# A change to a kernel

A Trainium2 kernel in Tile for eight cores. Each change is traced through the code before it is run; then its result is given, and at the end why.

## The inputs

From the reference program:

~~~python
kernel_name = 'mk_rec_standalone_d1_rec_r8_aebe8f'
_drawn_inputs = setup_float32
def setup_float32(seed: int=0):
    np.random.seed(seed)
    _w = jnp.asarray
    def _rec_inputs():
        import jax
        import jax.numpy as jnp
        _rk = jax.random.key(0)
        r_w_features = jax.random.uniform(jax.random.fold_in(_rk, 1), (1024, 5120), jnp.float32, 0.0, 1)
        r_b_features = jax.random.uniform(jax.random.fold_in(_rk, 2), (1024, 5120), jnp.float32, 0.0, 1)
        r_white_to_move = jax.random.uniform(jax.random.fold_in(_rk, 3), (1024, 1), jnp.float32, 0.0, 0.999707)
        return (r_w_features, r_b_features, r_white_to_move)
    r_w_features, r_b_features, r_white_to_move = _rec_inputs()
    def _L0_rec_setup():
        import jax, jax.numpy as jnp
        import numpy as np
        INPUT_LAYER_SIZE = 5120
        L1, L2, L3 = (256, 32, 32)
        key = jax.random.key(0)
        ks = jax.random.split(key, 12)
        B = 512
        w_features = jax.random.uniform(ks[0], (B, INPUT_LAYER_SIZE), dtype=jnp.float32)
        b_features = jax.random.uniform(ks[1], (B, INPUT_LAYER_SIZE), dtype=jnp.float32)
        white_to_move = jax.random.uniform(ks[2], (B, 1), dtype=jnp.float32)
        s_in = 1.0 / np.sqrt(INPUT_LAYER_SIZE)
        s1 = 1.0 / np.sqrt(2 * L1)
        s2 = 1.0 / np.sqrt(L2)
        s3 = 1.0 / np.sqrt(L3)
        W_in = jax.random.uniform(ks[3], (L1, INPUT_LAYER_SIZE), jnp.float32, -s_in, s_in)
        b_in = jax.random.uniform(ks[4], (L1,), jnp.float32, -s_in, s_in)
        W1 = jax.random.uniform(ks[5], (L2, 2 * L1), jnp.float32, -s1, s1)
        b1 = jax.random.uniform(ks[6], (L2,), jnp.float32, -s1, s1)
        W2 = jax.random.uniform(ks[7], (L3, L2), jnp.float32, -s2, s2)
        b2 = jax.random.uniform(ks[8], (L3,), jnp.float32, -s2, s2)
        W3 = jax.random.uniform(ks[9], (1, L3), jnp.float32, -s3, s3)
        b3 = jax.random.uniform(ks[10], (1,), jnp.float32, -s3, s3)
        return {'w_features': w_features, 'b_features': b_features, 'white_to_move': white_to_move, 'W_in': W_in, 'b_in': b_in, 'W1': W1, 'b1': b1, 'W2': W2, 'b2': b2, 'W3': W3, 'b3': b3}
    _L0_rec_all = _L0_rec_setup()
    _L0_rec_in = {k: v for k, v in _L0_rec_all.items() if k in ('W_in', 'b_in', 'W1', 'b1', 'W2', 'b2', 'W3', 'b3')}
    del _L0_rec_all
    return {'r_w_features': r_w_features, 'r_b_features': r_b_features, 'r_white_to_move': r_white_to_move, 'L0_rec_W_in': _L0_rec_in['W_in'], 'L0_rec_b_in': _L0_rec_in['b_in'], 'L0_rec_W1': _L0_rec_in['W1'], 'L0_rec_b1': _L0_rec_in['b1'], 'L0_rec_W2': _L0_rec_in['W2'], 'L0_rec_b2': _L0_rec_in['b2'], 'L0_rec_W3': _L0_rec_in['W3'], 'L0_rec_b3': _L0_rec_in['b3']}
def setup_float32(seed=0):
    import zlib
    import numpy as np
    out = dict(_drawn_inputs(seed))
    spreads = {}
    factors = {}
    for name, (base, spread) in spreads.items():
        noise = np.random.default_rng([zlib.crc32(name.encode()), seed]).standard_normal(out[name].shape)
        drawn = base * np.exp(spread * noise) if base else spread * noise
        out[name] = jnp.asarray(drawn.astype(out[name].dtype))
    for name, factor in factors.items():
        out[name] = (out[name] * factor).astype(out[name].dtype)
    return out
def setup_inputs():
    return {k: jnp.asarray(v).astype(jnp.bfloat16) for k, v in setup_float32(0).items()}
~~~

## The kernel

This version passes the check below.

~~~python
import concourse.bass as bass
import concourse.tile as tile
from concourse import mybir
from concourse.libnrt import (
    PhysicalAddress,
    get_dma_mask_from_physical,
    logical_to_physical_core_id,
)
from concourse.masks import make_identity
BF = mybir.dt.bfloat16
F32 = mybir.dt.float32
ALU = mybir.AluOpType
AF = mybir.ActivationFunctionType
POOL = mybir.EngineType.Pool
KG = ("core_b", "hbm")
PE = mybir.EngineType.PE
def input_shard_spec():
    return {
        "r_w_features": ("core_a", KG),
        "r_b_features": ("core_a", KG),
        "L0_rec_W_in": (None, KG),
    }
def _peer(arm, rank):
    first = arm.logical - arm.logical % 8
    return logical_to_physical_core_id(first + rank, arm.node_id_4 & 1, trn_type="TRN2")
def _pick(mask, taken, n):
    got = [e for e in range(16) if (mask >> e) & 1 and not (taken >> e) & 1][:n]
    assert len(got) == n
    return sum(1 << e for e in got)
def kernel(tc, ins, outs):
    nc = tc.nc
    feats = (ins["r_w_features"], ins["r_b_features"])
    W = ins["L0_rec_W_in"]
    t = ins["r_white_to_move"]
    out = outs[0]
    NB = 5
    NC = 8
    GROUPS = ((0, 1, 2), (3, 4), (5,), (6,))
    SEM = (0, 1, 2, 2)
    NG = 3
    QR = 16
    GR = [QR * len(cs) for cs in GROUPS]
    with (
        tc.sbuf_pool(name="sb", bufs=1) as sb,
        tc.psum_pool(name="acc", bufs=3) as acc,
        tc.psum_pool(name="ps", bufs=1) as ps,
        tc.manual_schedule(),
    ):
        def load(dst, src, eng=nc.sync):
            eng.dma_start(out=dst, in_=src.rearrange("r (a k) -> a r k", a=4))
        WN = [sb.tile([128, 1280], BF, name="WN0")] + [sb.tile([128, 640], BF, name=f"WN1{i}") for i in range(2)]
        FN = [[sb.tile([128, 640], BF, name=f"FN{c}_{x}") for x in range(2)] for c in range(NC)]
        WT = [sb.tile([128, NB, 128], F32, name=f"WT{h}") for h in range(2)]
        FT = [sb.tile([128, NB, 128], F32, name=f"FT{c}") for c in range(NC)]
        def load_w(h):
            if h == 0:
                load(WN[0][:], W[0:128])
            else:
                load(WN[1][:], W[128:192])
                load(WN[2][:], W[192:256])
        def load_f(c, eng=nc.sync, colours=(0, 1)):
            for x in colours:
                load(FN[c][x][:], feats[x][64 * c : 64 * c + 64], eng)
        load_w(0)
        load_f(0)
        load_w(1)
        load_f(1)
        load_f(2, colours=(0,))
        load_f(3, colours=(0,))
        for c in (4, 7, 5, 6):
            load_f(c)
        zer = sb.tile([128, 512], BF, name="zer")
        nc.vector.memset(zer[:], 0.0)
        ones = sb.tile([1, 256], BF, name="ones")
        nc.vector.memset(ones[:], 1.0)
        dump = sb.tile([1, 256], BF, name="dump")
        nc.scalar.activation(out=dump[:], in_=ones[:], func=AF.Copy)
        def warm(n):
            wps = acc.tile([128, 256], F32, name="pa")
            for i in range(n):
                nc.tensor.matmul(wps[:], zer[:, 0:128], zer[:, 0:256], start=True, stop=True)
        warm(13)
        rvL = [sb.tile([128, 4, 32], BF, name=f"rvL{i}") for i in range(2)]
        fin = sb.tile([1, 2, 512], BF, name="fin")
        hid = sb.tile([128, 4, 80], BF, name="hid")
        h2 = [hid[:, i] for i in range(2)]
        h3 = [hid[:, 2 + i] for i in range(2)]
        W1T = sb.tile([128, 4, 128], BF, name="W1T")
        W23 = sb.tile([128, 2, 128], BF, name="W23")
        W2T, W3T = W23[:, 0], W23[:, 1]
        nc.scalar.activation(out=W1T[:].rearrange("p m o -> p (m o)"), in_=zer[:], func=AF.Copy)
        nc.scalar.activation(out=W23[:].rearrange("p m o -> p (m o)"), in_=zer[:, 0:256], func=AF.Copy)
        nc.vector.memset(hid[:], 0.0)
        nc.vector.memset(hid[32:33], 1.0)
        nil = sb.tile([128, 96], BF, name="nil")
        nc.vector.memset(nil[:], 0.0)
        ident = sb.tile([128, 128], BF, name="ident")
        g = nc.gpsimd
        bin_ = sb.tile([128, 2], BF, name="bin")
        binr = sb.tile([1, 256], BF, name="binr")
        b1c = sb.tile([128, 1], BF, name="b1c")
        tcol = sb.tile([128, 1], BF, name="tcol")
        with nc.allow_non_contiguous_dma(reason="32 biases"):
            g.dma_start(out=binr[:], in_=ins["L0_rec_b_in"][:].unsqueeze(0))
            g.memset(b1c[:], 0.0)
            g.memset(tcol[:], 0.0)
            g.dma_start(out=b1c[0:32, :], in_=ins["L0_rec_b1"][:].unsqueeze(1))
        make_identity(nc, ident[:])
        g.memset(fin[:], 0.0)
        nident = sb.tile([128, 128], BF, name="nident")
        nc.scalar.activation(out=nident[:], in_=ident[:], func=AF.Copy, scale=-1.0)
        hident = sb.tile([128, 128], BF, name="hident")
        nc.scalar.activation(out=hident[:], in_=ident[:], func=AF.Copy, scale=0.5)
        b4 = sb.tile([128, 2], F32, name="b4")
        tN = sb.tile([128, 2], BF, name="tN")
        tNf = sb.tile([128, 2], F32, name="tNf")
        tO = sb.tile([128, 80], F32, name="tO")
        tO2 = sb.tile([128, 32], F32, name="tO2")
        W1N = sb.tile([32, 512], BF, name="W1N")
        late = sb.tile([1, 2], BF, name="late")
        W2N = sb.tile([32, 32], BF, name="W2N")
        rv = [sb.tile([128, 4, 4 * n], BF, name=f"rv{i}") for i, n in enumerate(GR[:2])]
        rvG = sb.tile([128, 2, 4, 4 * QR], BF, name="rvG")
        rv += [rvG[:, n] for n in range(2)]
        load_f(2, g, (1,))
        load_f(3, g, (1,))
        pid = g.partition_id()
        half = (pid // 4) * 512
        tN_row = half + 448
        tq = t[bass.ds(half + (pid % 4) * 16, 7 * 64), :].rearrange("(c r) o -> c r o", r=64)
        with nc.allow_non_contiguous_dma(reason="112 rows"):
            g.dma_start(out=tcol[0:112, :], in_=tq[:, 0:16, :])
        with nc.allow_non_contiguous_dma(reason="64 rows"):
            g.dma_start(
                out=tN[:],
                in_=t[bass.ds(tN_row, 64), :].rearrange("(i u) o -> o i u", u=2).to_broadcast([4, 32, 2]),
            )
        def small_loads():
            nc.sync.dma_start(out=W1N[:], in_=ins["L0_rec_W1"][:, :])
            nc.sync.dma_start(out=W2N[:], in_=ins["L0_rec_W2"][:, :])
            nc.sync.dma_start(out=W2T[32:33, 0:32], in_=ins["L0_rec_b2"][:].unsqueeze(0))
            with nc.allow_non_contiguous_dma(reason="32 weights"):
                nc.sync.dma_start(out=W3T[0:32, 0:1], in_=ins["L0_rec_W3"][:, :].rearrange("o k -> k o"))
            nc.sync.dma_start(out=W3T[32:33, 0:1], in_=ins["L0_rec_b3"][:].unsqueeze(0))
        small_loads()
        def tr_rows(dst, src, n=2):
            nc.vector.transpose(
                out=dst.rearrange("p b (i u) -> p u b i", u=n),
                in_=src.bitcast(F32).rearrange("p (u b j) -> p u b j", u=n, b=NB),
            )
        def tr_w(h):
            if h == 0:
                tr_rows(WT[0][:], WN[0][:], 4)
            else:
                for i in range(2):
                    tr_rows(WT[1][:, :, 64 * i : 64 * i + 64], WN[1 + i][:])
        def tr_f(c, colours=(0, 1)):
            for x in colours:
                tr_rows(FT[c][:, :, 64 * x : 64 * x + 64], FN[c][x][:])
        def bf_view(tile_):
            v = tile_[:].rearrange("p b r -> p (b r)").bitcast(BF)
            return v.rearrange("p (b r e) -> p b e r", b=NB, e=2)
        with tc.collective(
            replica_groups=[list(range(8))],
            shared_outs=[v[:] for v in rv[:2]] + [rvG[:]] + [v[:] for v in rvL] + [fin[:], nil[:]],
            sems=NG + 3,
        ) as cc:
            pa = {}
            fins = (fin[:, :, 0:320], fin[:, :, 320:512])
            def mm(c, h, colours=None):
                if (c, h) not in pa:
                    pa[c, h] = acc.tile([128, 256], F32, name="pa")
                wv, fv = bf_view(WT[h]), bf_view(FT[c])
                for cols in (slice(0, 128),) if colours is None else [slice(64 * x, 64 * x + 64) for x in colours]:
                    for k in range(2 * NB):
                        b, e = divmod(k, 2)
                        nc.tensor.matmul(pa[c, h][:, cols], wv[:, b, e], fv[:, b, e, cols], start=(k == 0), stop=(k == 2 * NB - 1))
            def engines(arm, r, dst, n, taken=0):
                return _pick(get_dma_mask_from_physical(_peer(arm, r), _peer(arm, dst)), taken, n)
            def to(arm, dst, mask, src, ap, sem):
                ph = PhysicalAddress.from_phys(_peer(arm, dst))
                return bass.RemoteDMATransfer(
                    dma_engine_mask=mask, srcs=[src], dsts=[bass.Dst(ap, rid=arm.pa.rid, pnc=ph.pnc, write_sem=sem.sem)]
                )
            def each_core(*sends):
                for arm in tc.SwitchCoreId([POOL], n=512):
                    for send in sends:
                        send(arm, arm.logical % 8)
            def send_group(gi):
                def send(arm, r):
                    A, me = divmod(r, 4)
                    taken, tr = 0, []
                    for d in range(4):
                        m = engines(arm, r, 4 * A + d, 4, taken)
                        taken |= m
                        src = E[gi][:, d].rearrange("p h x i -> p (h x i)")
                        tr.append(to(arm, 4 * A + d, m, src, rv[gi][:, me], cc.sems[SEM[gi]]))
                    cc.remote_dma_fused(tr)
                return send
            def got_groups(*gs):
                cc.wait_inc(cc.sems[SEM[gs[0]]], 16 * len(gs), acquire=[rvG[:] if gi > 1 else rv[gi][:] for gi in gs[:1]])
            def self_signals(*parts):
                def send(arm, r):
                    if r == 0:
                        return
                    me = PhysicalAddress.from_phys(_peer(arm, r)).pnc
                    m = engines(arm, r, r, 16)
                    for k in parts:
                        dst = bass.Dst(
                            nil[:, 16 * k + 16 : 16 * k + 32], rid=arm.pa.rid, pnc=me, write_sem=cc.sems[NG + 2].sem
                        )
                        cc.remote_dma_fused([bass.RemoteDMATransfer(dma_engine_mask=m, srcs=[nil[:, 0:16]], dsts=[dst])])
                return send
            def send_last(i):
                def send(arm, r):
                    A, me = divmod(r, 4)
                    taken, tr = 0, []
                    for d in range(4):
                        m = engines(arm, r, 4 * A + d, 4, taken)
                        taken |= m
                        tr.append(to(arm, 4 * A + d, m, EL[i][:, d], rvL[i][:, me], cc.sems[NG + i]))
                    cc.remote_dma_fused(tr)
                return send
            def got_last(i):
                cc.wait_inc(cc.sems[NG + i], 16, acquire=[rvL[i][:]])
            def send_y(i, y, chunks):
                def send(arm, r):
                    A, me = divmod(r, 4)
                    taken, tr = 0, []
                    for j, c in enumerate(chunks):
                        m = engines(arm, r, 0, 1, taken)
                        taken |= m
                        at = 64 * j + QR * me
                        tr.append(to(arm, 0, m, y[:, QR * j : QR * j + QR], fins[i][:, A, at : at + QR], cc.sems[NG + 2]))
                    cc.remote_dma_fused(tr)
                return send
            def got_y():
                cc.wait_inc(cc.sems[NG + 2], 8 * 8, acquire=[fin[:]])
            E = [sb.tile([128, 4, 2, 2, n], BF, name=f"E{i}") for i, n in enumerate(GR)]
            EL = [sb.tile([128, 4, 32], BF, name=f"EL{i}") for i in range(2)]
            def evac(c, h):
                if c == 7:
                    nc.scalar.activation(
                        out=EL[h][:].rearrange("p q (x i) -> p q x i", x=2),
                        in_=pa[c, h][:, 0:128].rearrange("p (x q i) -> p q x i", x=2, q=4),
                        func=AF.Copy,
                    )
                    return
                gi = [i for i, cs in enumerate(GROUPS) if c in cs][0]
                at = QR * GROUPS[gi].index(c)
                nc.scalar.activation(
                    out=E[gi][:, :, h, :, at : at + QR].rearrange("p q x i -> p x q i"),
                    in_=pa[c, h][:, 0:128].rearrange("p (x q i) -> p x q i", x=2, q=4),
                    func=AF.Identity,
                    bias=b4[:, h : h + 1],
                )
            NM = GR[2] + GR[3]
            NR = [GR[0] + GR[1], NM + QR]
            S0 = sb.tile([128, 4, NR[0]], F32, name="S0")
            S1 = [ps.tile([128, 2, NM], F32, name=f"S1{j}") for j in range(2)]
            S2 = ps.tile([128, 4, QR], F32, name="S2")
            s2 = [sb.tile([128, 2, 4 * GR[i]], F32, name=f"s2{i}") for i in range(2)]
            H1 = {}
            Y = [sb.tile([1, NR[i]], BF, name=f"y{i}") for i in range(2)]
            u0 = sb.tile([128, 2, NR[0]], F32, name="u0")
            d0 = sb.tile([128, 2, NR[0]], F32, name="d0")
            def sum0(i, eng, between=lambda: None):
                o = sum(GR[:i])
                eng.tensor_tensor(s2[i][:], rv[i][:, 0:2], rv[i][:, 2:4], ALU.add)
                between()
                s2v = s2[i][:].rearrange("p s (x i) -> p s x i", x=4)
                eng.tensor_tensor(S0[:, :, o : o + GR[i]], s2v[:, 0], s2v[:, 1], ALU.add)
            def diff0(i, eng):
                o = sum(GR[:i])
                r = slice(o, o + GR[i])
                Sv = S0[:].rearrange("p (h c) r -> p h c r", c=2)
                eng.tensor_tensor(d0[:, :, r], Sv[:, :, 0, r], Sv[:, :, 1, r], ALU.subtract)
            def mix0_scale():
                nc.vector.tensor_tensor(u0[:], d0[:], tO[:].unsqueeze(1).to_broadcast([128, 2, NR[0]]), ALU.mult)
            def reduce1():
                for j, wts in enumerate(((ident, nident), (hident, hident))):
                    o = S1[j][:].rearrange("p h (n i) -> p n h i", n=2)
                    for x in range(2):
                        for s in range(4):
                            v = rvG[:, :, s].rearrange("p n (h x i) -> p n h x i", h=2, x=2)[:, :, :, x]
                            nc.tensor.matmul(o, wts[x][:], v, start=(x == 0 and s == 0), stop=(x == 1 and s == 3))
            def bias2():
                nc.tensor.matmul(
                    S2[:].rearrange("p (x h) i -> p x h i", x=2),
                    ident[:],
                    bin_[:].unsqueeze(1).unsqueeze(3).to_broadcast([128, 2, 2, QR]),
                    start=True,
                    stop=False,
                )
            def reduce2(h):
                o = S2[:].rearrange("p (x h) i -> p h x i", x=2)[:, h]
                for s in range(4):
                    v = rvL[h][:, s].rearrange("p (x i) -> p x i", x=2)
                    nc.tensor.matmul(o, ident[:], v, start=False, stop=(h == 1 and s == 3))
            def clip2():
                nc.vector.tensor_scalar(
                    H1[1][:, :, NM:], S2[:], 0.0, 1.0, ALU.max, ALU.min
                )
            AM = [sb.tile([128, 4, n], BF, name=f"a{i}") for i, n in enumerate((NR[0], NM))]
            for i in range(2):
                H1[i] = sb.tile([128, 4, NR[i]], BF, name=f"h1{i}")
            u1 = sb.tile([128, 2, NM], F32, name="u1")
            def mix0_add():
                Sv = S0[:].rearrange("p (h c) r -> p h c r", c=2)
                nc.vector.tensor_tensor(AM[0][:, 0:2], Sv[:, :, 1], u0[:], ALU.add)
                nc.vector.tensor_tensor(AM[0][:, 2:4], Sv[:, :, 0], u0[:], ALU.subtract)
            def mix1_scale():
                nc.vector.tensor_tensor(u1[:], S1[0][:], tO2[:].unsqueeze(1).to_broadcast([128, 2, NM]), ALU.mult)
            def mix1_add():
                nc.vector.tensor_tensor(AM[1][:, 0:2], S1[1][:], u1[:], ALU.add)
                nc.vector.tensor_tensor(AM[1][:, 2:4], S1[1][:], u1[:], ALU.subtract)
            def clip1(i):
                nc.vector.tensor_scalar(H1[i][:, :, 0 : (NR[0], NM)[i]], AM[i][:], 0.0, 1.0, ALU.max, ALU.min)
            def l1_bias(i):
                nc.tensor.matmul(
                    PL[i][0][:, 0 : NR[i]], ident[:], b1c[:].to_broadcast([128, NR[i]]), start=True, stop=False
                )
            def l1(i):
                for m in range(4):
                    nc.tensor.matmul(PL[i][0][:, 0 : NR[i]], W1T[:, m], H1[i][:, m], start=False, stop=(m == 3))
            def clip(i, layer):
                n = NR[i]
                dst = (h2, h3)[layer - 1][i][0:32, 0:n]
                nc.vector.tensor_scalar(dst, PL[i][layer - 1][0:32, 0:n], 0.0, 1.0, ALU.max, ALU.min)
            def l2(i):
                nc.tensor.matmul(PL[i][1][:, 0 : NR[i]], W2T, h2[i][:, 0 : NR[i]], start=True, stop=True)
            def l3(i):
                nc.tensor.matmul(PL[i][2][:, 0 : NR[i]], W3T, h3[i][:, 0 : NR[i]], start=True, stop=True)
            def ycopy(i):
                src = PL[i][2][0:1, 0 : NR[i]]
                nc.scalar.activation(out=Y[i][:], in_=src, func=AF.Copy)
            def spread_t():
                wp = acc.tile([128, 256], F32, name="pa")[:, 0:112]
                nc.tensor.matmul(wp, tcol[:].to_broadcast([128, 128]), ident[:, 0:112], start=True, stop=True)
                nc.scalar.activation(out=tO[:], in_=wp[:, 0:80], func=AF.Copy)
                nc.scalar.activation(out=tO2[:], in_=wp[:, 80:112], func=AF.Copy, bias=-0.5)
            def small_transposes():
                wp = acc.tile([128, 256], F32, name="pa")[:, 0:128]
                for m in range(4):
                    nc.tensor.matmul(
                        wp[:, 32 * m : 32 * m + 32], W1N[:, 128 * m : 128 * m + 128], ident[0:32, 0:32], start=True, stop=True
                    )
                nc.scalar.activation(out=W1T[:, :, 0:32], in_=wp.rearrange("p (m o) -> p m o", m=4), func=AF.Copy)
            def add7(x):
                nc.vector.tensor_tensor(X7[x][:], FN[7][1 - x][:], p7[:], (ALU.add, ALU.subtract)[x])
            def tr7(x):
                tr_rows(FT[7][:, :, 64 * x : 64 * x + 64], X7[x][:])
            def scale7(u):
                k = slice(320 * u, 320 * u + 320)
                nc.scalar.activation(out=p7[:, k], in_=d7[:, k], func=AF.Copy, scale=tNf[:, u : u + 1])
            def bias_columns():
                wp = acc.tile([128, 256], F32, name="pa")[:, 0:2]
                for h in range(2):
                    nc.tensor.matmul(
                        wp[:, h : h + 1], binr[:, 128 * h : 128 * h + 128], ones[:, 0:1], start=True, stop=True
                    )
                nc.scalar.activation(out=bin_[:], in_=wp, func=AF.Copy)
                nc.scalar.activation(out=b4[:], in_=wp, func=AF.Copy, scale=0.25)
            d7 = sb.tile([128, 640], BF, name="d7")
            p7 = sb.tile([128, 640], BF, name="p7")
            X7 = [sb.tile([128, 640], BF, name=f"X7{x}") for x in range(2)]
            PLL = [ps.tile([128, 512], F32, name=f"PL{i}") for i in range(2)]
            PL = [[p[:, 128 * j : 128 * j + 128] for j in range(3)] for p in PLL]
            def chunk(c):
                for h in range(2):
                    mm(c, h)
                    evac(c, h)
            def by_colour(c):
                for x in range(2):
                    for h in range(2):
                        mm(c, h, (x,))
                for h in range(2):
                    evac(c, h)
            bias_columns()
            warm(4)
            for i in range(2):
                l1_bias(i)
            bias2()
            warm(2)
            tr_w(0)
            tr_f(0)
            tr_w(1)
            mm(0, 0, (0, 1))
            evac(0, 0)
            mm(0, 1)
            evac(0, 1)
            tr_f(1)
            by_colour(1)
            tr_f(2, (1, 0))
            each_core(self_signals(0, 1, 2))
            mm(2, 0, (1, 0))
            evac(2, 0)
            mm(2, 1)
            evac(2, 1)
            tr_f(3, (1, 0))
            nc.scalar.activation(out=tNf[:], in_=tN[:], func=AF.Copy)
            spread_t()
            chunk(3)
            tr_f(4)
            nc.vector.tensor_tensor(d7[:], FN[7][0][:], FN[7][1][:], ALU.subtract)
            tr_f(5)
            for h in range(2):
                mm(4, h)
                scale7(h)
                evac(4, h)
            nc.gpsimd.tensor_copy(late[:], FN[5][0][0:1, 0:2])
            each_core(send_group(0), send_group(1))
            got_groups(0)
            sum0(0, nc.gpsimd)
            diff0(0, nc.gpsimd)
            by_colour(5)
            tr_f(6, (0,))
            add7(0)
            tr_f(6, (1,))
            add7(1)
            tr7(0)
            tr7(1)
            by_colour(6)
            mm(7, 0, (0, 1))
            evac(7, 0)
            mm(7, 1)
            evac(7, 1)
            each_core(self_signals(3), send_group(2), send_group(3), send_last(0), send_last(1))
            small_transposes()
            got_groups(1)
            sum0(1, nc.vector, lambda: nc.vector.transpose(out=W2T[0:32, 0:32], in_=W2N[:]))
            diff0(1, nc.vector)
            mix0_scale()
            mix0_add()
            got_groups(2, 3)
            got_last(0)
            got_last(1)
            reduce1()
            mix1_scale()
            clip1(0)
            mix1_add()
            reduce2(0)
            reduce2(1)
            l1(0)
            clip2()
            clip1(1)
            l1(1)
            clip(0, 1)
            l2(0)
            clip(1, 1)
            l2(1)
            clip(0, 2)
            l3(0)
            ycopy(0)
            clip(1, 2)
            l3(1)
            ycopy(1)
            each_core(send_y(0, Y[0], GROUPS[0] + GROUPS[1]), send_y(1, Y[1], GROUPS[2] + GROUPS[3] + (7,)))
            got_y()
        nc.sync.dma_start(out=out[:, :].rearrange("(a r) o -> o a r", a=2), in_=fin[:])
~~~

## The check

Each version is built for the chip and then run in the instruction-level simulator with its race detector on. The run must end, and the outputs must be finite and agree with the reference within bounds. A version can fail by a data race, a semaphore race, a deadlock, NaN or inf, wrong values, a read of memory that it has not written, or a refusal by the build. The simulator fills memory that was never written with NaN and refuses most reads of bytes that still belong to an earlier tile. Tile gives a tile its slot at its first write; tiles of one tag take their slots in the order in which the code first writes them, while other ready work may be reordered; a deadlock over slots is found when the kernel is built.

## Change 1, to the kernel above

~~~diff
--- before.py
+++ after.py
@@ -85,10 +85,12 @@
         hid = sb.tile([128, 4, 80], BF, name="hid")
         h2 = [hid[:, i] for i in range(2)]
         h3 = [hid[:, 2 + i] for i in range(2)]
+        W1N = sb.tile([128, 512], BF, name="W1N")
         W1T = sb.tile([128, 4, 128], BF, name="W1T")
         W23 = sb.tile([128, 2, 128], BF, name="W23")
         W2T, W3T = W23[:, 0], W23[:, 1]
         nc.scalar.activation(out=W1T[:].rearrange("p m o -> p (m o)"), in_=zer[:], func=AF.Copy)
+        nc.scalar.activation(out=W1N[:], in_=zer[:], func=AF.Copy)
         nc.scalar.activation(out=W23[:].rearrange("p m o -> p (m o)"), in_=zer[:, 0:256], func=AF.Copy)
         nc.vector.memset(hid[:], 0.0)
         nc.vector.memset(hid[32:33], 1.0)
@@ -116,7 +118,6 @@
         tNf = sb.tile([128, 2], F32, name="tNf")
         tO = sb.tile([128, 80], F32, name="tO")
         tO2 = sb.tile([128, 32], F32, name="tO2")
-        W1N = sb.tile([32, 512], BF, name="W1N")
         late = sb.tile([1, 2], BF, name="late")
         W2N = sb.tile([32, 32], BF, name="W2N")
         rv = [sb.tile([128, 4, 4 * n], BF, name=f"rv{i}") for i, n in enumerate(GR[:2])]
@@ -136,7 +137,7 @@
                 in_=t[bass.ds(tN_row, 64), :].rearrange("(i u) o -> o i u", u=2).to_broadcast([4, 32, 2]),
             )
         def small_loads():
-            nc.sync.dma_start(out=W1N[:], in_=ins["L0_rec_W1"][:, :])
+            nc.sync.dma_start(out=W1N[0:32], in_=ins["L0_rec_W1"][:, :])
             nc.sync.dma_start(out=W2N[:], in_=ins["L0_rec_W2"][:, :])
             nc.sync.dma_start(out=W2T[32:33, 0:32], in_=ins["L0_rec_b2"][:].unsqueeze(0))
             with nc.allow_non_contiguous_dma(reason="32 weights"):
@@ -238,11 +239,11 @@
                 cc.wait_inc(cc.sems[NG + 2], 8 * 8, acquire=[fin[:]])
             E = [sb.tile([128, 4, 2, 2, n], BF, name=f"E{i}") for i, n in enumerate(GR)]
             EL = [sb.tile([128, 4, 32], BF, name=f"EL{i}") for i in range(2)]
-            def evac(c, h):
+            def evac(c, h, colours=slice(0, 2)):
                 if c == 7:
                     nc.scalar.activation(
-                        out=EL[h][:].rearrange("p q (x i) -> p q x i", x=2),
-                        in_=pa[c, h][:, 0:128].rearrange("p (x q i) -> p q x i", x=2, q=4),
+                        out=EL[h][:].rearrange("p q (x i) -> p q x i", x=2)[:, :, colours],
+                        in_=pa[c, h][:, 0:128].rearrange("p (x q i) -> p q x i", x=2, q=4)[:, :, colours],
                         func=AF.Copy,
                     )
                     return
@@ -270,11 +271,9 @@
                 between()
                 s2v = s2[i][:].rearrange("p s (x i) -> p s x i", x=4)
                 eng.tensor_tensor(S0[:, :, o : o + GR[i]], s2v[:, 0], s2v[:, 1], ALU.add)
-            def diff0(i, eng):
-                o = sum(GR[:i])
-                r = slice(o, o + GR[i])
+            def diff0():
                 Sv = S0[:].rearrange("p (h c) r -> p h c r", c=2)
-                eng.tensor_tensor(d0[:, :, r], Sv[:, :, 0, r], Sv[:, :, 1, r], ALU.subtract)
+                nc.vector.tensor_tensor(d0[:], Sv[:, :, 0], Sv[:, :, 1], ALU.subtract)
             def mix0_scale():
                 nc.vector.tensor_tensor(u0[:], d0[:], tO[:].unsqueeze(1).to_broadcast([128, 2, NR[0]]), ALU.mult)
             def reduce1():
@@ -305,10 +304,9 @@
             for i in range(2):
                 H1[i] = sb.tile([128, 4, NR[i]], BF, name=f"h1{i}")
             u1 = sb.tile([128, 2, NM], F32, name="u1")
-            def mix0_add():
+            def mix0_add(x):
                 Sv = S0[:].rearrange("p (h c) r -> p h c r", c=2)
-                nc.vector.tensor_tensor(AM[0][:, 0:2], Sv[:, :, 1], u0[:], ALU.add)
-                nc.vector.tensor_tensor(AM[0][:, 2:4], Sv[:, :, 0], u0[:], ALU.subtract)
+                nc.vector.tensor_tensor(AM[0][:, 2 * x : 2 * x + 2], Sv[:, :, 1 - x], u0[:], (ALU.add, ALU.subtract)[x])
             def mix1_scale():
                 nc.vector.tensor_tensor(u1[:], S1[0][:], tO2[:].unsqueeze(1).to_broadcast([128, 2, NM]), ALU.mult)
             def mix1_add():
@@ -343,7 +341,7 @@
                 wp = acc.tile([128, 256], F32, name="pa")[:, 0:128]
                 for m in range(4):
                     nc.tensor.matmul(
-                        wp[:, 32 * m : 32 * m + 32], W1N[:, 128 * m : 128 * m + 128], ident[0:32, 0:32], start=True, stop=True
+                        wp[:, 32 * m : 32 * m + 32], W1N[:, 128 * m : 128 * m + 128], ident[:, 0:32], start=True, stop=True
                     )
                 nc.scalar.activation(out=W1T[:, :, 0:32], in_=wp.rearrange("p (m o) -> p m o", m=4), func=AF.Copy)
             def add7(x):
@@ -409,11 +407,10 @@
                 scale7(h)
                 evac(4, h)
             nc.gpsimd.tensor_copy(late[:], FN[5][0][0:1, 0:2])
-            each_core(send_group(0), send_group(1))
+            by_colour(5)
+            each_core(send_group(0), send_group(1), send_group(2))
             got_groups(0)
             sum0(0, nc.gpsimd)
-            diff0(0, nc.gpsimd)
-            by_colour(5)
             tr_f(6, (0,))
             add7(0)
             tr_f(6, (1,))
@@ -423,27 +420,29 @@
             by_colour(6)
             mm(7, 0, (0, 1))
             evac(7, 0)
-            mm(7, 1)
-            evac(7, 1)
-            each_core(self_signals(3), send_group(2), send_group(3), send_last(0), send_last(1))
+            for x in range(2):
+                mm(7, 1, (x,))
+                evac(7, 1, slice(x, x + 1))
+            each_core(self_signals(3), send_group(3), send_last(0), send_last(1))
             small_transposes()
             got_groups(1)
             sum0(1, nc.vector, lambda: nc.vector.transpose(out=W2T[0:32, 0:32], in_=W2N[:]))
-            diff0(1, nc.vector)
+            diff0()
             mix0_scale()
-            mix0_add()
             got_groups(2, 3)
             got_last(0)
             got_last(1)
             reduce1()
+            mix0_add(0)
             mix1_scale()
+            mix0_add(1)
+            mix1_add()
             clip1(0)
-            mix1_add()
             reduce2(0)
             reduce2(1)
             l1(0)
+            clip1(1)
             clip2()
-            clip1(1)
             l1(1)
             clip(0, 1)
             l2(0)
~~~

### Trace

1. The diff, hunk by hunk.
- W1N grows from [32, 512] to [128, 512], moves up beside W1T, and gets a ScalarE zero fill from `zer`.
- The old `W1N` declaration goes, and its load now targets `W1N[0:32]` on the sync queue.
- `evac` gains `colours`, used only in the c == 7 branch (EL, PSUM tag "pa").
- `diff0` loses its arguments: one VectorE subtract over all of S0 into d0.
- `mix0_add` is split by x (AM[0]).
- `small_transposes` contracts over 128 rows with `ident[:, 0:32]`.
- `by_colour(5)` moves ahead of the first group send, which also takes group 2. The Pool diff0 goes.
- `mm(7, 1)` and its evacuation are split by colour, and the last send list drops group 2.
- The tail reorders mix0_add, mix1_add, clip1 and clip2.

2. W1N: who writes all 128 rows? `nc.scalar.activation(out=W1N[:], in_=zer[:], func=AF.Copy)` copies [128, 512] zeros, both shapes 512 wide, after `nc.vector.memset(zer[:], 0.0)`. The load `W1N[0:32]` comes later in code and overlaps that write, so Tile makes the DMA wait for ScalarE. Could that wait stall the loop of loads? It sits in `small_loads()`, behind the feature loads in code, and ScalarE's fill waits only on VectorE's memset. No circle. Space does not grow: a [32, 512] tile already reserved 1024 bytes on every partition.

3. Values of the transposes. For m = 0 the product is out[p, o] = sum over k of W1N[k, p] * ident[k, o], k = 0..127, o = 0..31. Only k = o contributes, giving W1N[o, p]; rows 32..127 are finite zeros and meet zeros in ident. For m = 3 it is W1N[o, 384 + p]. Stationary is 128 by 128, moving is 128 by 32, both bf16 from partition 0. The result equals the old K = 32 product, and the ScalarE copy into `W1T[:, :, 0:32]` is untouched.

4. The split of chunk 7. First trip: `mm(7, 1, (0,))` allocates pa[7, 1] and writes columns 0..63 with ten matmuls, start at k = 0, stop at k = 9. `evac(7, 1, slice(0, 1))` reads it. The view `p (x q i) -> p q x i` of 128 columns has x step 64, q step 16, i of 16; slicing `[:, :, 0:1]` gives [128, 4, 1, 16]. The output view of EL[1], [128, 4, 32] with x = 2, slices to the same shape. Second trip: columns 64..127 land in EL[1][:, q, 16:32]. Together all 32 elements per q are written, in the `(x i)` order that `reduce2` reads.

5. Does the second trip's matmul collide with the first trip's read in that bank? ScalarE reads columns 0..63 while PE would write 64..127 of one bank, and the Trainium skill's PSUM page says a different address in the same bank and quadrant still collides. Both accesses are to one Tile tensor, and Tile serialises a same-bank pair of two engines within a tensor. So the k = 0 matmul of x = 1 waits for the first evacuation. Its start flag clears the bits of the whole bank, not the data, and the x = 0 sum was already finished and read. No lost accumulation.

6. PSUM slots. Tag "pa" has bufs 3, and the other pool holds S10, S11, S2, PL0, PL1: 3 + 5 = 8 banks, unchanged. The order of first writes stays (4,0), (4,1), (5,0), (5,1), (6,0), (6,1), (7,0), (7,1), small_transposes. `by_colour` keeps two live; the third back is freed by its ScalarE evacuation, which waits on no Pool work. The slot after (7,1) needs (6,1)'s slot released, and its evac is earlier in code. No slot cycle.

7. Group 2 sent early. The Pool queue now holds the `late` copy, sends 0, 1, 2, then the work behind got_groups(0). Send 2 reads `E[2][:, d]`, both h halves written by `evac(5, h)`, now placed before the send in code. Those need FT[5] (VectorE), the FN[5] loads and b4; none waits for sum0(0). So send 2's data cannot wait on a peer's message. The destination rvG[:, 0] is in `shared_outs`, and no local instruction writes it; its first reader is reduce1, behind `got_groups(2, 3)`. Does an early arrival endanger it? No earlier use of rvG exists inside or before the collective.

8. Semaphore counts. Group 2 and group 3 both use sems[2]. Each receiver gets 4 senders times 4 engines = 16 per group, 32 in total, and got_groups(2, 3) waits for 16 * 2 = 32. Could group 3's increments stand in for group 2's? No: 32 is the sum of both, so neither can be missing. sems[0] and sems[1] still receive 16 and meet waits of 16. sems[5] on core 0 gets 8 cores times (5 + 3) = 64; on another core four self signals of 16 give 64. These lists are unchanged in total: parts 0, 1, 2 early and 3 late.

9. Send masks. In `send_group(2)`, `taken` starts at 0 and picks 4 engines for each of four destinations. It is the same function with the same arguments, only in another `SwitchCoreId`; of the two switches changed, the first holds three fused sends, the second four instead of five. The capacity of the remote queue is not in the printed lines; the second one's old list held more sends than either new one.

10. `diff0()`. GR is [48, 32, 16, 16], so NR[0] = 80. sum0(0) on Pool writes S0 columns 0..47; sum0(1) on VectorE writes 48..79. Both precede diff0 in code, so Tile gives VectorE a wait on Pool. `Sv[:, :, 0]` is [128, 2, 80], matching d0. Every column of S0 is written before being read, and d0 is fully written before mix0_scale. fp32 inputs from SBUF, both at partition 0, are legal. The subtraction is the same arithmetic.

11. `mix0_add`. x = 0: AM[0][:, 0:2] = Sv[:, :, 1] + u0. x = 1: AM[0][:, 2:4] = Sv[:, :, 0] - u0. These equal the removed lines. clip1(0) follows both, so AM[0] is whole when read.

12. The VectorE order is now mix0_add(0), mix1_scale, mix0_add(1), mix1_add, clip1(0), clip1(1), clip2, clip(0, 1). mix1_scale takes S1[0] from PSUM and tO2 from SBUF; mix1_add takes S1[1] and u1: one PSUM input each. PE order is reduce1, reduce2(0), reduce2(1), l1(0), l1(1). mix1_add needs reduce1; l1(0) needs clip1(0); clip2 needs reduce2(1), ahead of l1(0) on PE. No cycle. clip1(1) writes H1[1] columns 0..31 and clip2 32..47, disjoint, both before l1(1).

13. Accumulation in PL: l1_bias opened each PL bank earlier. l2(0) starts in PL0 only after l1(0) ended, because h2[0] comes from clip(0, 1). l1(1) is in PL1, a separate bank. The swap of the clips cannot disturb either.

14. Weighing. Data, counts, slots and queue order all close. The riskiest new access is the second colour of mm(7, 1) writing the bank ScalarE has just read, closed by Tile's ordering of same-bank accesses within pa[7, 1]; the early group 2 send is next, closed by the 32-count wait before reduce1. The remaining doubt lies in the unprinted remote-queue handling. The forecast is a pass.

Verdict before the run: it passes the check (chance of passing: 88 in 100).

### Result

The version passed the check.

## Why change 1 passed

A near version read memory that it had not written, or went out of bounds:

~~~text
concourse.bass_interp.WorkerFailure: Worker process crashed during simulation: 1 (exit code 1), 2 (exit code 1), 3 (exit code 1)
Worker 1 raised RuntimeError: Attempt to read data for sbuf tensor h10_245 (id: 78) accessed memory that's uninitialized
(The other workers' errors are in this exception's `raised`, and on stderr.)
~~~

From that version to this one:

~~~diff
--- before.py
+++ after.py
@@ -438,8 +438,8 @@
             mix0_add(1)
             mix1_add()
+            clip1(0)
             reduce2(0)
             reduce2(1)
             l1(0)
-            clip1(0)
             clip1(1)
             clip2()
~~~

The easiest place to break was the reordered tail, where `l1(0)` reads `H1[0][:, m]` for m = 0..3. The only writer of that tile is `clip1(0)`, through `H1[i][:, :, 0 : (NR[0], NM)[i]]`. With i = 0 this covers all 80 columns of `H1[0]`, exactly what the four matmuls read. In this version `clip1(0)` stands after both `mix0_add` calls and before `l1(0)`, so TensorE's read depends on VectorE's write.

The near version differed only in that `clip1(0)` stood after `l1(0)`. Its message names `h10_245`; `H1[0]` is the tile named `h1{i}` with i = 0. Dependencies are traced in code order, so a read written ahead of its writer has no producer to wait for. Nothing else fills `H1[0]`: `hid` and `W1T` get zero or constant fills, this tile gets none. The bytes were therefore unwritten, and workers 1, 2 and 3 stopped.

The deciding rule is code order between a tile's first write and its read. It comes from the code and the message. The kernel before the change kept it too, with `clip1(0)` before `mix1_add()` and `l1(0)`.

On a chip. No chip run of this version is shown, and a pass in the simulator leaves that open.

The trace in hindsight. Steps 11 and 12 carry the deciding place: "clip1(0) follows both" and "l1(0) needs clip1(0)" fit the code. The trace looked there for a cycle and wholeness of AM[0], and never asked whether `H1[0]` is written before `l1(0)` reads it; step 14 ranked the bank of pa[7, 1] first.

Step 6 is false in "which waits on no Pool work": `evac(5, h)` and `evac(6, h)` use `b4`, made from `binr`, loaded by `g.dma_start`. That load stands before every send, so no cycle follows.

Step 9 left the remote queue's capacity open; the pass settles it for the simulator only. Recounted: 3 + 5 banks, 32 on `cc.sems[2]`, 64 on `cc.sems[NG + 2]`.

To carry over. When calls in a Tile kernel's tail are reordered, check for each reader that the call writing its tile still stands earlier in the code; needing a result creates no wait on a writer placed later.
